# A change to a kernel

A Trainium2 kernel in Tile for eight cores. Each change is traced through the code before it is run; then its result is given, and at the end why.

## The reference

~~~python
import numpy as np
import jax
import jax.numpy as jnp
def _softmax(x, axis=-1):
    return jax.nn.softmax(x, axis=axis)
def _gelu(x):
    return jax.nn.gelu(x, approximate=True)
def _silu(x):
    return jax.nn.silu(x)
def _sigmoid(x):
    return jax.nn.sigmoid(x)
def _layernorm(x, axis=-1, eps=1e-05):
    m = jnp.mean(x, axis=axis, keepdims=True)
    v = jnp.var(x, axis=axis, keepdims=True)
    return (x - m) / jnp.sqrt(v + eps)
def _scatter_add(tgt, idx, src, axis=0):
    return tgt.at[idx].add(src)
def _segment_sum(src, seg, n):
    return jax.ops.segment_sum(src, seg, n)
kernel_name = 'mk_adj_resnorm_d1_adj_r2_8ebe4a'
def setup_float32(seed: int=0):
    np.random.seed(seed)
    _w = jnp.asarray
    def _rec_inputs():
        import jax
        import jax.numpy as jnp
        _gk = jax.random.key(0)
        x = -0.003407 + 1.001 * jax.random.normal(jax.random.fold_in(_gk, 1), (32, 256, 128), jnp.float32)
        _a = jax.random.bernoulli(jax.random.fold_in(_gk, 2), 0.0078125, (32, 256, 256))
        _a = jnp.logical_or(_a, jnp.swapaxes(_a, -1, -2))
        _a = jnp.logical_or(_a, jnp.eye(256, dtype=bool))
        _af = _a.astype(jnp.float32)
        _af = _af * jax.random.uniform(jax.random.fold_in(_gk, 3), (32, 256, 256), jnp.float32, 0.05, 0.999994)
        adj = _af
        return (x, adj)
    x, adj = _rec_inputs()
    def _L0_gnn_setup():
        import jax, jax.numpy as jnp
        import numpy as np
        LN_EPS = 1e-05
        def _layernorm(x, gamma, beta):
            mu = jnp.mean(x, axis=-1, keepdims=True)
            var = jnp.mean(jnp.square(x - mu), axis=-1, keepdims=True)
            return (x - mu) * jax.lax.rsqrt(var + LN_EPS) * gamma + beta
        key = jax.random.key(0)
        ks = jax.random.split(key, 10)
        B, N, D, O = (2, 256, 128, 128)
        node_features = jax.random.normal(ks[0], (B, N, D), dtype=jnp.float32)
        adjacency = jax.random.uniform(ks[1], (B, N, N), dtype=jnp.float32)
        s1 = 1.0 / np.sqrt(2 * D)
        s2 = 1.0 / np.sqrt(D + O)
        W1 = jax.random.uniform(ks[2], (2 * D, O), jnp.float32, -s1, s1)
        b1 = jax.random.uniform(ks[3], (O,), jnp.float32, -s1, s1)
        g1 = jnp.ones((O,), jnp.float32)
        be1 = jnp.zeros((O,), jnp.float32)
        W2 = jax.random.uniform(ks[4], (D + O, O), jnp.float32, -s2, s2)
        b2 = jax.random.uniform(ks[5], (O,), jnp.float32, -s2, s2)
        g2 = jnp.ones((O,), jnp.float32)
        be2 = jnp.zeros((O,), jnp.float32)
        return {'node_features': node_features, 'adjacency': adjacency, 'W1': W1, 'b1': b1, 'g1': g1, 'be1': be1, 'W2': W2, 'b2': b2, 'g2': g2, 'be2': be2}
    _L0_gnn_all = _L0_gnn_setup()
    _L0_gnn_in = {k: v for k, v in _L0_gnn_all.items() if k in ('W1', 'b1', 'g1', 'be1', 'W2', 'b2', 'g2', 'be2')}
    del _L0_gnn_all
    return {'x': x, 'adj': adj, 'L0_gnn_W1': _L0_gnn_in['W1'], 'L0_gnn_b1': _L0_gnn_in['b1'], 'L0_gnn_g1': _L0_gnn_in['g1'], 'L0_gnn_be1': _L0_gnn_in['be1'], 'L0_gnn_W2': _L0_gnn_in['W2'], 'L0_gnn_b2': _L0_gnn_in['b2'], 'L0_gnn_g2': _L0_gnn_in['g2'], 'L0_gnn_be2': _L0_gnn_in['be2']}
def reference_float32(x, adj, L0_gnn_W1, L0_gnn_b1, L0_gnn_g1, L0_gnn_be1, L0_gnn_W2, L0_gnn_b2, L0_gnn_g2, L0_gnn_be2):
    import jax
    import jax.numpy as jnp
    def _L0_gnn_ref(node_features, adjacency, W1, b1, g1, be1, W2, b2, g2, be2):
        import jax, jax.numpy as jnp
        import numpy as np
        LN_EPS = 1e-05
        def _layernorm(x, gamma, beta):
            mu = jnp.mean(x, axis=-1, keepdims=True)
            var = jnp.mean(jnp.square(x - mu), axis=-1, keepdims=True)
            return (x - mu) * jax.lax.rsqrt(var + LN_EPS) * gamma + beta
        B, N, D = node_features.shape
        m_j = jnp.einsum('bnd,do->bno', node_features, W1[:D])
        m_i = jnp.einsum('bnd,do->bno', node_features, W1[D:])
        pre = m_j[:, None, :, :] + m_i[:, :, None, :] + b1
        msg = jax.nn.gelu(_layernorm(pre, g1, be1), approximate=False)
        agg = jnp.einsum('bijo,bij->bio', msg, adjacency)
        upd_in = jnp.concatenate([node_features, agg], axis=-1)
        updated = _layernorm(upd_in @ W2 + b2, g2, be2)
        return updated
    x = _layernorm(x + _L0_gnn_ref(x, adj, L0_gnn_W1, L0_gnn_b1, L0_gnn_g1, L0_gnn_be1, L0_gnn_W2, L0_gnn_b2, L0_gnn_g2, L0_gnn_be2), axis=-1)
    return x
_drawn_inputs = setup_float32
def setup_float32(seed=0):
    import zlib
    import numpy as np
    out = dict(_drawn_inputs(seed))
    spreads = {'L0_gnn_g1': (1.0, 0.2),
     'L0_gnn_be1': (0.0, 0.1),
     'L0_gnn_g2': (1.0, 0.2),
     'L0_gnn_be2': (0.0, 0.1)}
    factors = {}
    for name, (base, spread) in spreads.items():
        noise = np.random.default_rng([zlib.crc32(name.encode()), seed]).standard_normal(out[name].shape)
        drawn = base * np.exp(spread * noise) if base else spread * noise
        out[name] = jnp.asarray(drawn.astype(out[name].dtype))
    for name, factor in factors.items():
        out[name] = (out[name] * factor).astype(out[name].dtype)
    return out
def setup_inputs():
    return {k: jnp.asarray(v).astype(jnp.bfloat16) for k, v in setup_float32(0).items()}
def reference(**inputs):
    out = reference_float32(**{k: v.astype(jnp.float32) for k, v in inputs.items()})
    return jax.tree.map(lambda v: v.astype(jnp.bfloat16), out)
~~~

## The kernel

This version passes the check below. Lines that stand in the diff are not repeated here, as marked.

~~~python
import ml_dtypes
import numpy as np
import concourse.bass as bass
import concourse.tile as tile
from concourse import mybir
F32 = mybir.dt.float32
BF16 = mybir.dt.bfloat16
F16 = mybir.dt.float16
I32 = mybir.dt.int32
U16 = mybir.dt.uint16
ALU = mybir.AluOpType
ACTF = mybir.ActivationFunctionType
AX = mybir.AxisListType
NG = 4
# ... lines 15 to 22 stand in the diff
    ax = ("core_a", "core_b", "hbm")
    return {"x": (ax, None, None), "adj": (ax, None, None)}
def _bcast(ap, n):
    return ap[None, :].broadcast_to([n, ap.shape[0]])
def kernel(tc: tile.TileContext, ins: dict, outs: list) -> None:
# ... lines 28 to 39 stand in the diff
    with (
        tc.sbuf_pool(name="const", bufs=1) as cp,
        tc.sbuf_pool(name="work", bufs=2) as wp,
        tc.psum_pool(name="ps", bufs=1) as pp,
# ... lines 44 to 82 stand in the diff
        nc.gpsimd.memset(brow[:], 0.0)
        mhalf = cp.tile([128, 2], F32, name="mhalf")
        nc.gpsimd.memset(mhalf[:], -0.5)
        quarter = cp.tile([128, 1], BF16, name="quarter")
        nc.gpsimd.memset(quarter[:], 0.25 / 128)
        onesb = cp.tile([128, 256], BF16, name="onesb")
        nc.vector.memset(onesb[:], 1.0)
        rank_e = cp.tile([128, OC], F32, name="rank_e")
# ... lines 91 to 109 stand in the diff
                for t in range(2):
                    nc.tensor.transpose(pat[:, jc, t * 128 : (t + 1) * 128], ad[:, t, jc::2], identb)
            mT = wp.tile([128, 2, 256], BF16, name=f"mT{tag}", bufs=bufs)
            nc.vector.tensor_scalar(mT[:], pat[:].bitcast(U16), 0.0, None, op0=ALU.not_equal)
            if cnt is not None:
                for t in range(2):
                    for jc in range(2):
                        cnt(t, jc, mT[:, jc, t * 128 : (t + 1) * 128])
            return mT
        def ranks(mT, bufs, tag, bank="ga"):
            pX = pp.tile([128, 2, 256], F32, name=bank, bufs=3)
            for t in range(2):
                for jc in range(2):
                    nc.tensor.matmul(pX[:, t], mT[:, jc, t * 128 : (t + 1) * 128], U[:, jc], start=(t == 0 and jc == 0), stop=(t == 1 and jc == 1))
            X = wp.tile([128, 2, 256], F32, name=f"X{tag}", bufs=bufs)
            nc.scalar.activation(X[:], pX[:], ACTF.Relu, scale=65536.0)
            Xh = X[:].rearrange("p t j -> p (t j)").bitcast(BF16).rearrange("p (t j b) -> p t j b", t=2, b=2)[:, :, :, 1]
            pXT = pp.tile([128, 2, 256], BF16, name=bank, bufs=3)
            for jc in range(2):
                for t in range(2):
                    nc.tensor.transpose(pXT[:, jc, t * 128 : (t + 1) * 128], Xh[:, t, jc::2], identb)
            XT = wp.tile([128, 2, 256], BF16, name=f"XT{tag}", bufs=bufs)
            nc.vector.tensor_copy(XT[:], pXT[:])
# ... lines 133 to 140 stand in the diff
                nc.tensor.matmul(
                    pcnt[:, g, t : t + 1], mT, onesb[:, 0:1], start=(g == 0 and t == 0 and jc == 0), stop=(g == NG - 1 and t == 1 and jc == 1)
                )
            return cnt
        MT = []
        def neg_mean(w, n, name):
            m = cp.tile([128, 2], F32, name=f"{name}_m")
            nc.vector.reduce_sum(m[0:n], w, axis=AX.X)
            nc.vector.tensor_scalar(m[0:n], m[0:n], -1.0 / 128, None, op0=ALU.mult)
            return m
        m1 = neg_mean(w1[:], 128, "w1")
        w1c = cp.tile([128, 2, 128], BF16, name="w1c")
        m1b = cp.tile([128, 1], F32, name="m1b")
        nc.vector.tensor_scalar(m1b[:], m1[:, 1:2], 2.0, None, op0=ALU.mult)
        nc.scalar.activation(w1c[:, 0], w1[:, 0], ACTF.Identity, bias=m1[:, 0:1])
        nc.scalar.activation(w1c[:, 1], w1[:, 1], ACTF.Identity, bias=m1b[:], scale=2.0)
        w1cg = cp.tile([128, 2, 128], BF16, name="w1cg")
        for h in range(2):
            nc.vector.scalar_tensor_tensor(w1cg[:, h], w1[:, h], m1[:, h : h + 1], vec["g1"][:], op0=ALU.add, op1=ALU.mult)
        def centred_row(out_c, out_g, k, gk, p):
            sm = cp.tile([64, 1], F32, name=f"{k}_s")
            nc.vector.reduce_sum(sm[p : p + 1], vec[k][p : p + 1], axis=AX.X)
            m = cp.tile([64, 1], F32, name=f"{k}_m")
            nc.vector.tensor_scalar(m[p : p + 1], sm[p : p + 1], -1.0 / 128, None, op0=ALU.mult)
# ... lines 165 to 175 stand in the diff
                nc.tensor.transpose(pxt[:, t * 128 : (t + 1) * 128], xg[:, t], identb)
            xt = wp.tile([128, 256], BF16, name=f"xt{tag}", bufs=bufs)
            nc.scalar.copy(xt[:], pxt[:])
            pmt = pp.tile([128, 2, 256], F32, name="ga", bufs=3)
            nc.tensor.matmul(pmt[:, 0], w1c[:, 0], xt[:], start=True, stop=False)
            nc.tensor.matmul(pmt[:, 1], w1c[:, 1], xt[:], start=False, stop=True)
            mt = wp.tile([128, 2, 256], BF16, name="mt")
            nc.scalar.copy(mt[:, 0].rearrange("o (p t) -> o t p", t=2), pmt[:, 0].rearrange("o (t p) -> o t p", t=2))
            nc.scalar.activation(mt[:, 1], pmt[:, 1], ACTF.Identity, bias=b1c2[:])
            sq = wp.tile([128, 2, 256], BF16, name="sq")
            nc.vector.tensor_tensor(sq[:], mt[:], mt[:], op=ALU.mult)
            psq = pp.tile([128, 2], F32, name="ga", bufs=3)
            for t in range(2):
                nc.tensor.matmul(psq[:, t : t + 1], sq[:, 1, t * 128 : (t + 1) * 128], quarter[:], start=(t == 0), stop=(t == 1))
            sqi = wp.tile([128, 2], F32, name="sqi")
            nc.scalar.copy(sqi[:], psq[:])
            pvar = pp.tile([128, 2, 256], F32, name="ga", bufs=3)
            for t in range(2):
                ts = slice(t * 128, (t + 1) * 128)
                nc.tensor.matmul(pvar[:, t], mt[:, 1, ts], mt[:, 0], start=(t == 0), stop=False)
                nc.tensor.matmul(pvar[:, t], onesb[:, 0:128], sq[:, 0], start=False, stop=(t == 1))
            var = wp.tile([128, 2, 256], BF16, name=f"var{tag}", bufs=bufs)
            for t in range(2):
# ... lines 199 to 214 stand in the diff
                nc.vector.tensor_scalar(S[:, k], XT, float((255 - k) * 65536), None, op0=ALU.is_equal)
            return S
        def top8(k1, k2, tag):
            kv = wp.tile([128, 2, 2, 8], F32, name=f"kv{tag}")
            for q, kk in ((0, k1), (1, k2)):
                for t in range(2):
                    nc.vector.max(out=kv[:, q, t], in_=kk[:, t])
            return kv
        def decode(kv, tag):
            kvi = wp.tile([128, 2, 2, 8], I32, name=f"kvi{tag}")
# ... lines 225 to 243 stand in the diff
            D = wp.tile([128, 2 * ns, 128], BF16, name=f"D{tag}", bufs=bufs)
            for t in range(2):
                nc.vector.tensor_tensor(
                    D[:, t * ns : (t + 1) * ns].rearrange("p k (a b) -> p k a b", b=2),
                    idt.rearrange("p (a b) -> p a b", b=2)[:, None].broadcast_to([128, ns, 64, 2]),
                    wb[:, t, 0:ns, None, :].broadcast_to([128, ns, 64, 2]),
                    op=ALU.mult,
                )
            return D
        def std_rows(std, tag, bufs):
# ... lines 254 to 260 stand in the diff
            for h in range(0, ns, 4):
                w = min(4, ns - h)
                c0 = t * ns + h
                pz = pp.tile([128, 4, 128], F32, name="pz", bufs=3)
                nc.tensor.matmul(pz[:, 0:w], identb, mr[:, t, 1][:, None, :].broadcast_to([128, w, 128]), start=True, stop=False)
                for kk in range(w):
                    for jc in range(2):
                        nc.tensor.matmul(pz[:, kk], S[:, h + kk, jc, ts], mr[:, jc, 0], start=False, stop=False)
                nc.tensor.matmul(pz[:, 0:w], stdt[:], be1blk[:, c0 : c0 + w, :], start=False, stop=True)
                msg = wp.tile([128, 4, 128], BF16, name=f"msg{tag}", bufs=4)
                for kk in range(w):
                    nc.scalar.activation(msg[:, kk], pz[:, kk], ACTF.Gelu, scale=rstd[:, c0 + kk : c0 + kk + 1])
                for kk in range(w):
                    k = h + kk
                    nc.tensor.matmul(pagg, msg[:, kk], D[:, c0 + kk], start=(start and k == 0), stop=(stop and last is None and k == ns - 1))
            if last is not None:
                nc.tensor.matmul(pagg, last[0], last[1][:, ts], start=False, stop=stop)
        G = [None] * NG
# ... lines 279 to 295 stand in the diff
        nc.tensor.matmul(poff[:, 0], upper, ov[:], start=True, stop=False)
        nc.tensor.matmul(poff[:, 0, :, 1], onesb[:, 0:128], ov[:, :, 0], start=False, stop=False)
        nc.tensor.matmul(poff[:, 1], onesb[:, 0:128], ov[:], start=False, stop=True)
        tot = cp.tile([128, NG], F32, name="tot")
        nc.vector.reduce_sum(tot[:], poff[:, 1], axis=AX.X)
        fl = cp.tile([128, 1], F32, name="fl")
        nc.vector.reduce_max(fl[:], tot[:], axis=AX.X)
        flag = cp.tile([128, 1], I32, name="flag")
        nc.vector.tensor_scalar(flag[:], fl[:], float(OC), None, op0=ALU.is_gt)
        nf = cp.tile([128, 1], F32, name="nf")
        nc.vector.tensor_scalar(nf[:], fl[:], float(OC), None, op0=ALU.is_le)
        identn = cp.tile([128, 128], BF16, name="identn")
        nc.vector.tensor_scalar(identn[:], identb, nf[:], None, op0=ALU.mult)
        offs = cp.tile([128, NG, 2], F16, name="offs")
        nc.vector.tensor_scalar(offs[:], poff[:, 0], 256.0, None, op0=ALU.min)
        noff = cp.tile([128, NG, 2], BF16, name="noff")
        nc.vector.tensor_scalar(noff[:], offs[:], -65536.0, None, op0=ALU.mult)
        half = cp.tile([128, NG, 2, 2], F16, name="half")
        nc.vector.tensor_scalar(half[:], ov[:, :, :, None].broadcast_to([128, NG, 2, 2]), 0.5, None, op0=ALU.mult)
        mid = cp.tile([128, NG, 2, 2], F16, name="mid")
        nc.vector.scalar_tensor_tensor(
            mid[:], half[:], -0.5, offs[:, :, :, None].broadcast_to([128, NG, 2, 2]), op0=ALU.add, op1=ALU.add
        )
        rank(1, "pz")
        rv = nc.values_load(flag[0:1, 0:1], min_val=0, max_val=1)
        with tc.If(rv > 0):
            with tc.For_i(0, NG, 1) as g:
                aF = wp.tile([128, 2, 256], BF16, name="aF", bufs=1)
                nc.vector.tensor_copy(aF[:], adjs[:, bass.ds(g, 1)].rearrange("p o t j -> p (o t) j"))
# ... lines 325 to 338 stand in the diff
                    kv = top8(k1, k2, "F")
                    for q, kk in ((0, k1), (1, k2)):
                        for t in range(2):
                            nc.vector.match_replace(out=kk[:, t], in_to_replace=kv[:, q, t], in_values=kk[:, t], imm_value=0.0)
# ... lines 343 to 389 stand in the diff
                for t in range(2):
                    nc.tensor.matmul(pov[:, jc], Xh[:, t, jc::2], A[:, 2 * g + t, 0:OC], start=(jc == 0 and t == 0), stop=False)
                    nc.tensor.matmul(pov[:, jc], noff[:, g, t : t + 1].broadcast_to([128, 128]), A[:, 2 * g + t, 0:OC], start=False, stop=False)
            for q, src in ((0, G[g]["var"]), (1, adjs[:, g])):
                for jc in range(2):
                    for t in range(2):
                        nc.tensor.matmul(pov[:, 2 + 2 * q + jc], src[:, t, jc::2], A[:, 2 * g + t, 0:OC], start=False, stop=(q == 1 and jc == 1 and t == 1))
            So = So_all[:, g]
            nc.vector.scalar_tensor_tensor(
                So[:, :, 0:OC], pov[:, 0:2], 1.0 / 65536, rank_e[:, None, :].broadcast_to([128, 2, OC]), op0=ALU.mult, op1=ALU.is_equal
            )
            prod = prod_all[:, g]
            nc.vector.tensor_tensor(
                prod[:, :, 0:OC].rearrange("p (q j) e -> p q j e", q=2),
                pov[:, 2:6].rearrange("p (q j) e -> p q j e", q=2),
                So[:, None, :, 0:OC].broadcast_to([128, 2, 2, OC]),
                op=ALU.mult,
            )
            pw = pp.tile([128, 2], F32, name="pov")
            for q in range(2):
                for jc in range(2):
                    nc.tensor.matmul(pw[:, q : q + 1], prod[:, 2 * q + jc], onesb[:, 0:1], start=(q == 0 and jc == 0), stop=(q == 1 and jc == 1))
            vo = wp.tile([128, 1], F32, name="vo")
            nc.vector.tensor_scalar(vo[:], pw[:, 0:1], EPS, None, op0=ALU.add)
            wo = wp.tile([128, 1], F32, name="wo")
            nc.vector.tensor_scalar(wo[:], pw[:, 1:2], nf[:], None, op0=ALU.mult)
            ro = wp.tile([128, 1], F32, name="ro")
            nc.gpsimd.tensor_tensor(ro[:], vo[:], mhalf[:, 0:1], op=ALU.pow)
            po = pp.tile([128, 128], F32, name="pov")
# ... lines 419 to 426 stand in the diff
            nc.scalar.activation(msgo[:], zo[:], ACTF.Gelu)
            pat = pp.tile([128, 256], BF16, name="pov")
            for t in range(2):
                nc.tensor.transpose(pat[:, t * 128 : (t + 1) * 128], A[:, 2 * g + t], identb)
            WA = wp.tile([128, 256], BF16, name="WA")
            nc.scalar.activation(WA[:], pat[:], ACTF.Copy, scale=wo[:])
            M[g].update(msgo=msgo, WA=WA)
        def msgs(g, ts=(0, 1), bank="pagg"):
            c = M[g]
            mr = G[g]["mr"]
            n = len(ts)
            pagg = pp.tile([128, n, 128], F32, name=bank)
            nc.tensor.matmul(pagg[:].rearrange("p t i -> p (t i)"), identb, aggx[:, g, ts[0] * 128 : (ts[-1] + 1) * 128], start=True, stop=False)
            for t in ts:
                messages(t, KS, c["S"], c["D"], mr, c["stdt"], c["rstd"], pagg[:, t - ts[0]], "M", False, t == ts[-1], last=(c["msgo"][:], c["WA"]))
# ... lines 442 to 453 stand in the diff
            pu = pp.tile([128, n, 256], F32, name="ga", bufs=3)
            ssq = wp.tile([128, n], F32, name=f"ssq{n}")
            junk = wp.tile([128, 128], F32, name="junk")
            s = wp.tile([128, n, 128], F32, name=f"s{n}")
            mv = wp.tile([128, n, 2], F32, name=f"mv{n}")
            osb = cp.tile([128, n, 128], BF16, name=f"osb{g}{ts[0]}")
            for q, t in enumerate(ts):
                nc.tensor.matmul(pu[:, q], xt[:, t * 128 : (t + 1) * 128], w2cg[:, 0].rearrange("p a b -> p (a b)"), start=(q == 0), stop=False)
                nc.tensor.matmul(pu[:, q], onesb[:, 0:128], brow[:].rearrange("p a b -> p (a b)"), start=False, stop=False)
            for q in range(n):
                nc.tensor.matmul(pu[:, q], aggt[:, q], w2cg[:, 1].rearrange("p a b -> p (a b)"), start=False, stop=(q == n - 1))
            for q in range(n):
                nc.scalar.activation(junk[:], pu[:, q, 0:128], ACTF.Square, scale=float(128 ** -0.5), accum_out=ssq[:, q : q + 1])
            r1 = wp.tile([128, n], F32, name=f"r1{n}")
            nc.vector.tensor_scalar(ssq[:], ssq[:], EPS, None, op0=ALU.add)
            nc.gpsimd.tensor_tensor(r1[:], ssq[:], mhalf[:, 0:n], op=ALU.pow)
            st6 = wp.tile([128, n, 6], F32, name=f"st6{n}")
            for q, t in enumerate(ts):
                nc.vector.scalar_tensor_tensor(
                    s[:, q], pu[:, q, 128:256], r1[:, q : q + 1], xbe2[:, g, t], op0=ALU.mult, op1=ALU.add
                )
                nc.vector.bn_stats(st6[:, q], s[:, q])
                nc.vector.bn_aggr(mv[:, q], st6[:, q])
            r3 = wp.tile([128, n], F32, name=f"r3{n}")
            nc.vector.tensor_scalar(r3[:], mv[:, :, 1], EPS, None, op0=ALU.add)
            nc.gpsimd.tensor_tensor(r3[:], r3[:], mhalf[:, 0:n], op=ALU.pow)
            for q in range(n):
                nc.vector.tensor_scalar(osb[:, q], s[:, q], mv[:, q, 0:1], r3[:, q : q + 1], op0=ALU.subtract, op1=ALU.mult)
            q = len(pieces)
            pieces.append((g, ts))
            inc = cc.remote_dma_broadcast_einops(
                every[g][:, :, ts[0] : ts[-1] + 1], osb[:], remote_sem=cc.sems[q], repeat="R p t f -> S p R t f"
# ... lines 486 to 504 stand in the diff
                step[0](*step[1:])
            for q, (g, ts) in enumerate(pieces):
                cc.wait_inc(cc.sems[q], incs[q], acquire=[every[g][:, :, ts[0] : ts[-1] + 1]])
        ovw = out.rearrange("(r g) (p t) d -> g p r (t d)", g=NG, t=2)
        for g in range(NG):
            nc.sync.dma_start(ovw[g], every[g][:].rearrange("p r t d -> p r (t d)"))
~~~

## The check

Each version is built for the chip and then run in the instruction-level simulator with its race detector on. The run must end, and the outputs must be finite and agree with the reference within bounds. A version can fail by a data race, a semaphore race, a deadlock, NaN or inf, wrong values, a read of memory that it has not written, or a refusal by the build. The simulator fills memory that was never written with NaN and refuses most reads of bytes that still belong to an earlier tile. Tile gives a tile its slot at its first write; tiles of one tag take their slots in the order in which the code first writes them, while other ready work may be reordered; a deadlock over slots is found when the kernel is built. The race detector takes semaphore waits and drains, with what follows from them, as order. Queue order serves between TensorE's matmuls and transposes, except in the row-tile case below; on another engine it does not order a compute instruction's write after an earlier compute instruction's read, whatever the distance. It also counts as data races, when nothing orders them, two engines on one PSUM bank and 32-partition quadrant, reads included; two matmuls from different row tiles of one tiling mode into one bank and quadrant; and two Pool instructions in which different Q7 cores both read or both write the same 16 partitions, the cores being counted from each operand's start partition. A wait on an engine's compute instruction covers its earlier compute instructions. Most reads of SBUF or PSUM bytes last written under another tensor's name are refused, padding included.

## Change 1, to the kernel above

~~~diff
--- before.py
+++ after.py
@@ -15,8 +15,6 @@
 KS = 8
 OC = 64
 NS = 2 * KS
-NB = NS + 1
-ONE = 32
 EPS = 1e-5
 MAGIC = 0x5F3759DF
 def input_shard_spec():
@@ -28,12 +26,11 @@
     nc = tc.nc
     x, adj = ins["x"], ins["adj"]
     out = outs[0]
-    cb = np.zeros((128, 256 + OC + NB), np.float32)
+    cb = np.zeros((128, 256 + OC + NS), np.float32)
     cb[:, 0:128] = np.eye(128)
     cb[:, 128:256] = np.triu(np.ones((128, 128)), 1)
     cb[:, 256 : 256 + OC] = np.arange(OC)
     cb[0:NS, 256 + OC : 256 + OC + NS] = np.eye(NS)
-    cb[ONE, 256 + OC :] = 1.0
     cbd = nc.inline_tensor(cb.astype(ml_dtypes.bfloat16), name="consts_b")
     u = 255.0 * np.eye(256) - np.triu(np.ones((256, 256)), 1)
     cud = nc.inline_tensor(u.astype(ml_dtypes.bfloat16).reshape(128, 2, 256), name="consts_u")
@@ -44,39 +41,39 @@
     ):
         xs = cp.tile([128, NG, 2, 128], BF16, name="xs")
         adjs = cp.tile([128, NG, 2, 256], BF16, name="adjs")
-        ch = cp.tile([128, 256 + OC + NB], BF16, name="ch")
+        ch = cp.tile([128, 256 + OC + NS], BF16, name="ch")
         U = cp.tile([128, 2, 256], BF16, name="U")
         w1 = cp.tile([128, 2, 128], BF16, name="w1")
         w2 = cp.tile([128, 2, 128], BF16, name="w2")
         vec = {}
-        for k, rows in (("g1", 128), ("b1", 64), ("be1", 128), ("g2", 128), ("be2", 128), ("b2", 1)):
+        for k, rows in (("g1", 128), ("b1", 1), ("be1", 128), ("g2", 128), ("be2", 128), ("b2", 1)):
             vec[k] = cp.tile([rows, 128], BF16, name=f"v_{k}")
-        def load_adj(eng, g):
-            eng.dma_start(adjs[:, g], adj[g].rearrange("(p t) j -> p t j", t=2))
-        def load_vec(eng, k):
-            eng.dma_start(vec[k][:], _bcast(ins[f"L0_gnn_{k}"], vec[k].shape[0]))
         b1col = cp.tile([128, 1], BF16, name="b1col")
-        load_adj(nc.sync, 0)
+        warm = cp.tile([128, 1], F32, name="warm")
+        def load_adj(g):
+            nc.sync.dma_start(adjs[:, g], adj[g].rearrange("(p t) j -> p t j", t=2))
+        def load_vec(k):
+            nc.sync.dma_start(vec[k][:], _bcast(ins[f"L0_gnn_{k}"], vec[k].shape[0]))
+        load_adj(0)
         nc.scalar.dma_start(w1[:], ins["L0_gnn_W1"].rearrange("(t p) o -> p t o", p=128))
         nc.sync.dma_start(ch[:], cbd[:])
         nc.scalar.dma_start(xs[:, 0:2], x[0:2].rearrange("g (p t) d -> p g t d", t=2))
         nc.sync.dma_start(U[:], cud[:])
-        load_vec(nc.scalar, "g1")
-        load_adj(nc.sync, 1)
-        nc.scalar.dma_start(b1col[:], ins["L0_gnn_b1"].rearrange("(p o) -> p o", o=1))
-        load_adj(nc.sync, 2)
-        load_adj(nc.sync, 3)
-        load_vec(nc.gpsimd, "b1")
-        load_vec(nc.gpsimd, "be1")
+        load_vec("be1")
+        load_adj(1)
+        nc.sync.dma_start(b1col[:], ins["L0_gnn_b1"].rearrange("(p o) -> p o", o=1))
+        load_vec("g1")
+        load_adj(2)
+        load_adj(3)
+        load_vec("b1")
         nc.sync.dma_start(xs[:, 2:4], x[2:4].rearrange("g (p t) d -> p g t d", t=2))
         nc.sync.dma_start(w2[:], ins["L0_gnn_W2"].rearrange("(t p) o -> p t o", p=128))
         for k in ("b2", "g2", "be2"):
-            load_vec(nc.sync, k)
+            load_vec(k)
         identb = ch[:, 0:128]
         upper = ch[:, 128:256]
         iota_e = ch[:, 256 : 256 + OC]
         sel = ch[:, 256 + OC :]
-        warm = cp.tile([128, 1], F32, name="warm")
         nc.vector.memset(warm[:], 0.0)
         nc.scalar.activation(warm[:], warm[:], ACTF.Gelu)
         brow = cp.tile([128, 2, 128], BF16, name="brow")
@@ -91,19 +88,24 @@
         nc.vector.tensor_scalar(rank_e[:], iota_e, -1.0, 255.0 - KS, op0=ALU.mult, op1=ALU.add)
         aggx = cp.tile([128, NG, 256], BF16, name="aggx")
         nc.vector.memset(aggx[:], 0.0)
-        rowv = cp.tile([64, 128], BF16, name="rowv")
-        nc.vector.memset(rowv[:], 0.0)
+        b1row = cp.tile([128, 128], BF16, name="b1row")
+        nc.vector.memset(b1row[:], 0.0)
         A = cp.tile([128, 2 * NG, 128], BF16, name="A")
         nc.gpsimd.memset(A[:, :, OC:], 0.0)
         So_all = cp.tile([128, NG, 2, 128], BF16, name="So_all")
         nc.gpsimd.memset(So_all[:, :, :, OC:], 0.0)
         prod_all = cp.tile([128, NG, 4, 128], BF16, name="prod_all")
         nc.gpsimd.memset(prod_all[:, :, :, OC:], 0.0)
-        be1blk = cp.tile([128, NB, 128], BF16, name="be1blk")
+        be1blk = cp.tile([128, NS, 128], BF16, name="be1blk")
         nc.vector.memset(be1blk[:], 0.0)
         stds = cp.tile([128, NG, 128], BF16, name="stds")
         nc.vector.memset(stds[:], 0.0)
-        nc.vector.memset(stds[:, :, ONE : ONE + 1], 1.0)
+        nc.gpsimd.tensor_tensor(
+            be1blk[0:NS],
+            sel[0:NS, :, None].broadcast_to([NS, NS, 128]),
+            vec["be1"][0:NS, None, :].broadcast_to([NS, NS, 128]),
+            op=ALU.mult,
+        )
         def edges(ad, bufs, tag, cnt=None):
             pat = pp.tile([128, 2, 256], BF16, name="pz", bufs=3)
             for jc in range(2):
@@ -133,8 +135,8 @@
             return X, Xh, XT
         def keys(X, bits, bufs, tag):
             k = wp.tile([128, 2, 256], F32, name=tag, bufs=bufs)
-            nc.gpsimd.tensor_tensor(k[:], X[:], bits.bitcast(U16), op=ALU.add)
-            return k
+            i = nc.gpsimd.tensor_tensor(k[:], X[:], bits.bitcast(U16), op=ALU.add)
+            return k, i
         pcnt = pp.tile([128, NG, 2], F32, name="pov")
         def counter(g):
             def cnt(t, jc, mT):
@@ -165,11 +167,12 @@
             if out_c is not None:
                 nc.vector.tensor_scalar(out_c, vec[k][p : p + 1], m[p : p + 1], None, op0=ALU.add)
             nc.vector.scalar_tensor_tensor(out_g, vec[k][p : p + 1], m[p : p + 1], vec[gk][p : p + 1], op0=ALU.add, op1=ALU.mult)
-        pb1 = pp.tile([128, 1], F32, name="ga", bufs=3)
-        nc.tensor.matmul(pb1[:], onesb[:, 0:128], b1col[:], start=True, stop=True)
         b1c2 = cp.tile([128, 1], F32, name="b1c2")
-        nc.vector.scalar_tensor_tensor(b1c2[:], pb1[:], -1.0 / 128, b1col[:], op0=ALU.mult, op1=ALU.add)
-        nc.vector.tensor_scalar(b1c2[:], b1c2[:], 2.0, None, op0=ALU.mult)
+        def bias_col():
+            pb1 = pp.tile([128, 1], F32, name="ga", bufs=3)
+            nc.tensor.matmul(pb1[:], onesb[:, 0:128], b1col[:], start=True, stop=True)
+            nc.vector.scalar_tensor_tensor(b1c2[:], pb1[:], -1.0 / 128, b1col[:], op0=ALU.mult, op1=ALU.add)
+            nc.vector.tensor_scalar(b1c2[:], b1c2[:], 2.0, None, op0=ALU.mult)
         def proj(xg, bufs, tag):
             pxt = pp.tile([128, 256], BF16, name="ga", bufs=3)
             for t in range(2):
@@ -199,16 +202,17 @@
                 nc.scalar.activation(var[:, t], pvar[:, t], ACTF.Relu, scale=1.0 / 128, bias=sqi[:, t : t + 1])
             pmr = pp.tile([128, 2, 256], F32, name="ga", bufs=3)
             for t in range(2):
-                nc.tensor.matmul(pmr[:, t], xt[:, t * 128 : (t + 1) * 128], w1cg[:].rearrange("p a b -> p (a b)"), start=(t == 0), stop=(t == 1))
+                nc.tensor.matmul(pmr[:, t], xt[:, t * 128 : (t + 1) * 128], w1cg[:].rearrange("p a b -> p (a b)"), start=(t == 0), stop=False)
+                nc.tensor.matmul(pmr[:, t, 128:256], onesb[:, 0:128], b1row[:], start=False, stop=(t == 1))
             mr = wp.tile([128, 2, 2, 128], BF16, name=f"mr{tag}", bufs=bufs)
             nc.scalar.copy(mr[:].rearrange("p a b c -> p a (b c)"), pmr[:])
             return dict(xt=xt, mr=mr, var=var)
         def rank(g, bank="ga"):
             X, Xh, XT = ranks(MT[g], NG, "", bank)
-            G[g] = dict(X=X, Xh=Xh, XT=XT, k1=keys(X, adjs[:, g], NG, "k1"))
+            G[g] = dict(X=X, Xh=Xh, XT=XT, k1=keys(X, adjs[:, g], NG, "k1")[0])
         def prep(g):
             G[g].update(proj(xs[:, g], NG, ""))
-            G[g]["k2"] = keys(G[g]["X"], G[g]["var"][:], NG, "k2")
+            G[g]["k2"], G[g]["k2i"] = keys(G[g]["X"], G[g]["var"][:], NG, "k2")
         def select(XT, ns, tag, bufs):
             S = wp.tile([128, ns, 2, 256], BF16, name=tag, bufs=bufs)
             for k in range(ns):
@@ -225,19 +229,22 @@
             nc.vector.tensor_copy(kvi[:], kv[:])
             low = kvi[:].rearrange("p q t k -> p (q t k)").bitcast(BF16).rearrange("p (q t k b) -> p q t k b", q=2, t=2, b=2)
             return low[:, 0, :, :, 0], low[:, 1, :, :, 0]
-        def rsqrt(ve, n, tag):
+        def rsqrt(ve, n, tag, half_std):
             yi = wp.tile([128, n], I32, name=f"yi{tag}")
             nc.vector.tensor_scalar(yi[:], ve.bitcast(I32), 1, None, op0=ALU.logical_shift_right)
             nc.vector.tensor_scalar(yi[:], yi[:], -1.0, float(MAGIC), op0=ALU.mult, op1=ALU.add)
             y = yi[:].bitcast(F32)
+            h = wp.tile([128, n], F32, name=f"nh{tag}")[:]
+            nc.vector.scalar_tensor_tensor(h, ve, 0.5, y, op0=ALU.mult, op1=ALU.mult)
             for it in range(2):
-                a = wp.tile([128, n], F32, name=f"na{tag}")
-                nc.vector.tensor_tensor(a[:], y, y, op=ALU.mult)
-                nc.vector.scalar_tensor_tensor(a[:], a[:], -0.5, ve, op0=ALU.mult, op1=ALU.mult)
+                r = wp.tile([128, n], F32, name=f"nr{tag}{it}")
+                nc.vector.tensor_tensor(r[:], h, y, op=ALU.mult)
+                h2 = half_std if it else wp.tile([128, n], F32, name=f"nh{tag}{it}")[:]
+                si = nc.vector.scalar_tensor_tensor(h2, r[:], -1.5, h, op0=ALU.add, op1=ALU.mult)
                 y2 = wp.tile([128, n], F32, name=f"ny{tag}{it}")
-                nc.vector.scalar_tensor_tensor(y2[:], a[:], 1.5, y, op0=ALU.add, op1=ALU.mult)
-                y = y2[:]
-            return y2
+                nc.vector.scalar_tensor_tensor(y2[:], r[:], -1.5, y, op0=ALU.add, op1=ALU.mult)
+                y, h = y2[:], h2
+            return y2, si
         def diag(idt, w2, ns, tag, bufs):
             wb = wp.tile([128, 2, 8, 2], BF16, name=f"wb{tag}")
             nc.vector.tensor_copy(wb[:], w2[:, :, :, None].broadcast_to([128, 2, 8, 2]))
@@ -254,7 +261,7 @@
             pst = pp.tile([128, 128], BF16, name="pov")
             nc.tensor.transpose(pst[:], std, identb)
             stdt = wp.tile([128, 128], BF16, name=f"stdt{tag}", bufs=bufs)
-            nc.vector.tensor_copy(stdt[:], pst[:])
+            nc.vector.tensor_scalar(stdt[:], pst[:], 2.0, None, op0=ALU.mult)
             return stdt
         def messages(t, ns, S, D, mr, stdt, rstd, pagg, tag, start, stop, last=None):
             ts = slice(t * 128, (t + 1) * 128)
@@ -279,17 +286,11 @@
         MT.append(edges(adjs[:, 0], NG, "", counter(0)))
         MT.append(edges(adjs[:, 1], NG, "", counter(1)))
         rank(0, "pz")
+        bias_col()
         prep(0)
         MT.append(edges(adjs[:, 2], NG, "", counter(2)))
         MT.append(edges(adjs[:, 3], NG, "", counter(3)))
-        nc.vector.tensor_copy(rowv[0:NS], vec["be1"][0:NS])
-        centred_row(None, rowv[ONE : ONE + 1], "b1", "g1", ONE)
-        nc.gpsimd.tensor_tensor(
-            be1blk[0:64],
-            sel[0:64, :, None].broadcast_to([64, NB, 128]),
-            rowv[:, None, :].broadcast_to([64, NB, 128]),
-            op=ALU.mult,
-        )
+        centred_row(None, b1row[0:1], "b1", "g1", 0)
         ov = cp.tile([128, NG, 2], BF16, name="ov")
         nc.vector.tensor_scalar(ov[:], pcnt[:], -float(KS), 0.0, op0=ALU.add, op1=ALU.max)
         poff = pp.tile([128, 2, NG, 2], F32, name="pov")
@@ -325,14 +326,13 @@
                 xF = wp.tile([128, 2, 128], BF16, name="xF", bufs=1)
                 nc.vector.tensor_copy(xF[:], xs[:, bass.ds(g, 1)].rearrange("p o t j -> p (o t) j"))
                 X, _, XT = ranks(edges(aF[:], 1, "F"), 1, "F")
-                k1 = keys(X, aF[:], 1, "k1F")
+                k1, _ = keys(X, aF[:], 1, "k1F")
                 c = proj(xF, 1, "F")
-                k2 = keys(X, c["var"][:], 1, "k2F")
+                k2, _ = keys(X, c["var"][:], 1, "k2F")
                 acc = wp.tile([128, 256], F32, name="accF", bufs=1)
                 nc.vector.memset(acc[:], 0.0)
                 std = wp.tile([128, 128], BF16, name="stdF", bufs=1)
                 nc.vector.memset(std[:], 0.0)
-                nc.vector.memset(std[:, ONE : ONE + 1], 1.0)
                 with tc.For_i(0, 32, 1):
                     S = select(XT[:], 8, "SF", 1)
                     nc.vector.tensor_scalar(XT[:], XT[:], 8.0 * 65536, None, op0=ALU.add)
@@ -343,47 +343,58 @@
                     w2f, v = decode(kv, "F")
                     ve = wp.tile([128, 16], F32, name="veF")
                     nc.vector.tensor_scalar(ve[:], v.rearrange("p t k -> p (t k)"), EPS, None, op0=ALU.add)
-                    rstd = rsqrt(ve[:], 16, "F")
+                    rstd, _ = rsqrt(ve[:], 16, "F", std[:, 0:16])
                     D = diag(identb, w2f, 8, "F", 1)
-                    nc.vector.tensor_tensor(std[:, 0:16], ve[:], rstd[:], op=ALU.mult)
                     stdt = std_rows(std[:], "F", 1)
                     pagg = pp.tile([128, 256], F32, name="pagg")
                     for t in range(2):
                         messages(t, 8, S, D, c["mr"], stdt, rstd, pagg[:, t * 128 : (t + 1) * 128], "F", t == 0, t == 1)
                     nc.vector.tensor_tensor(acc[:], acc[:], pagg[:], op=ALU.add)
                 nc.vector.tensor_copy(aggx[:, bass.ds(g, 1)].rearrange("p o f -> p (o f)"), acc[:])
-        E4 = [128, 2 * NG, OC // 2, 2]
-        dd = cp.tile([128, 2 * NG, OC], F16, name="dd")
-        nc.vector.tensor_tensor(
-            dd[:].rearrange("p c (a b) -> p c a b", b=2),
-            iota_e.rearrange("p (a b) -> p a b", b=2)[:, None].broadcast_to(E4),
-            mid[:].rearrange("p g t b -> p (g t) b")[:, :, None, :].broadcast_to(E4),
-            op=ALU.subtract,
-        )
-        dsq = cp.tile([128, 2 * NG, OC], BF16, name="dsq")
-        nc.vector.tensor_tensor(dsq[:], dd[:], dd[:], op=ALU.mult)
-        hsq = cp.tile([128, NG, 2, 2], BF16, name="hsq")
-        nc.vector.tensor_tensor(hsq[:], half[:], half[:], op=ALU.mult)
-        nc.vector.tensor_tensor(
-            A[:, :, 0:OC].rearrange("p c (a b) -> p c a b", b=2), dsq[:].rearrange("p c (a b) -> p c a b", b=2), hsq[:].rearrange("p g t b -> p (g t) b")[:, :, None, :].broadcast_to(E4), op=ALU.is_lt
-        )
+        def overflow_lists():
+            E4 = [128, 2 * NG, OC // 2, 2]
+            dd = cp.tile([128, 2 * NG, OC], F16, name="dd")
+            nc.vector.tensor_tensor(
+                dd[:].rearrange("p c (a b) -> p c a b", b=2),
+                iota_e.rearrange("p (a b) -> p a b", b=2)[:, None].broadcast_to(E4),
+                mid[:].rearrange("p g t b -> p (g t) b")[:, :, None, :].broadcast_to(E4),
+                op=ALU.subtract,
+            )
+            dsq = cp.tile([128, 2 * NG, OC], BF16, name="dsq")
+            nc.vector.tensor_tensor(dsq[:], dd[:], dd[:], op=ALU.mult)
+            hsq = cp.tile([128, NG, 2, 2], BF16, name="hsq")
+            nc.vector.tensor_tensor(hsq[:], half[:], half[:], op=ALU.mult)
+            nc.vector.tensor_tensor(
+                A[:, :, 0:OC].rearrange("p c (a b) -> p c a b", b=2), dsq[:].rearrange("p c (a b) -> p c a b", b=2), hsq[:].rearrange("p g t b -> p (g t) b")[:, :, None, :].broadcast_to(E4), op=ALU.is_lt
+            )
         w2cg = cp.tile([128, 2, 2, 128], BF16, name="w2cg")
         xbe2 = cp.tile([128, NG, 2, 128], F32, name="xbe2")
-        M = {("S", 0): select(G[0]["XT"][:], KS, "S", 2)}
+        M = {}
+        def late():
+            centred_row(brow[0:1, 0], brow[0:1, 1], "b2", "g2", 0)
+            m2 = neg_mean(w2[:], 128, "w2")
+            for h in range(2):
+                nc.scalar.activation(w2cg[:, h, 0], w2[:, h], ACTF.Identity, bias=m2[:, h : h + 1])
+                nc.vector.scalar_tensor_tensor(w2cg[:, h, 1], w2[:, h], m2[:, h : h + 1], vec["g2"][:], op0=ALU.add, op1=ALU.mult)
         def pre(g):
             mr = G[g]["mr"]
             kv = top8(G[g]["k1"], G[g]["k2"], "M")
             w2f, v = decode(kv, "M")
             ve = wp.tile([128, NS], F32, name="ve")
             nc.vector.tensor_scalar(ve[:].rearrange("p (t k) -> p t k", t=2), v[:, :, 0:KS], EPS, None, op0=ALU.add)
-            rstd = rsqrt(ve[:], NS, "M")
-            si = nc.vector.tensor_tensor(stds[:, g, 0:NS], ve[:], rstd[:], op=ALU.mult)
+            rstd, si = rsqrt(ve[:], NS, "M", stds[:, g, 0:NS])
             stdt = std_rows(stds[:, g], "M", 2)
-            D = diag(identn[:], w2f, KS, "M", 2)
+            if g == 0:
+                M["S", 0] = select(G[0]["XT"][:], KS, "S", 2)
+            with tc.issue_after(si.ins):
+                D = diag(identn[:], w2f, KS, "M", 2)
+                if g == 0:
+                    overflow_lists()
+                if g + 1 < NG:
+                    M["S", g + 1] = select(G[g + 1]["XT"][:], KS, "S", 2)
+                if g == 0:
+                    late()
             M[g] = dict(S=M.pop(("S", g)), D=D, stdt=stdt, rstd=rstd)
-            if g + 1 < NG:
-                with tc.issue_after(si.ins):
-                    M["S", g + 1] = select(G[g + 1]["XT"][:], KS, "S", 2)
             Xh = G[g]["Xh"]
             pov = pp.tile([128, 6, OC], F32, name="pov")
             for jc in range(2):
@@ -419,8 +430,7 @@
             for jc in range(2):
                 nc.tensor.matmul(po[:], So[:, jc], mr[:, jc, 0], start=(jc == 0), stop=False)
             for t in range(2):
-                nc.tensor.matmul(po[:], A[:, 2 * g + t], mr[:, t, 1], start=False, stop=False)
-            nc.tensor.matmul(po[:], stdt[:], be1blk[:, NS], start=False, stop=True)
+                nc.tensor.matmul(po[:], A[:, 2 * g + t], mr[:, t, 1], start=False, stop=(t == 1))
             zo = wp.tile([128, 128], F32, name="zo")
             nc.vector.scalar_tensor_tensor(zo[:], po[:], ro[:], vec["be1"][:], op0=ALU.mult, op1=ALU.add)
             msgo = wp.tile([128, 128], BF16, name="msgo")
@@ -442,12 +452,6 @@
             aggt = wp.tile([128, n, 128], BF16, name=f"aggt{n}")
             nc.scalar.copy(aggt[:], pagg[:])
             c["aggt", ts[0]] = aggt
-        def late():
-            centred_row(brow[0:1, 0], brow[0:1, 1], "b2", "g2", 0)
-            m2 = neg_mean(w2[:], 128, "w2")
-            for h in range(2):
-                nc.scalar.activation(w2cg[:, h, 0], w2[:, h], ACTF.Identity, bias=m2[:, h : h + 1])
-                nc.vector.scalar_tensor_tensor(w2cg[:, h, 1], w2[:, h], m2[:, h : h + 1], vec["g2"][:], op0=ALU.add, op1=ALU.mult)
         def update(g, ts=(0, 1)):
             xt, aggt = G[g]["xt"], M[g]["aggt", ts[0]]
             n = len(ts)
@@ -486,19 +490,21 @@
             )
             incs.append(inc)
         def residual():
-            nc.gpsimd.tensor_tensor(
-                xbe2[:].rearrange("p g t d -> p (g t) d"),
-                xs[:].rearrange("p g t d -> p (g t) d"),
-                vec["be2"][:, None, :].broadcast_to([128, 2 * NG, 128]),
-                op=ALU.add,
-            )
+            with tc.issue_after(G[2]["k2i"].ins):
+                for h in range(2):
+                    nc.gpsimd.tensor_tensor(
+                        xbe2[:, 2 * h : 2 * h + 2].rearrange("p g t d -> p (g t) d"),
+                        xs[:, 2 * h : 2 * h + 2].rearrange("p g t d -> p (g t) d"),
+                        vec["be2"][:, None, :].broadcast_to([128, NG, 128]),
+                        op=ALU.add,
+                    )
         pieces, incs = [], []
         every = [cp.tile([128, 8, 2, 128], BF16, name=f"every{g}") for g in range(NG)]
         with tc.collective(
             replica_groups=[list(range(8))], shared_outs=[e[:] for e in every], sems=NG + 1
         ) as cc:
             for step in (
-                (prep, 1), (pre, 0), (late,), (rank, 2), (prep, 2), (residual,), (pre, 1), (msgs, 0), (update, 0),
+                (prep, 1), (pre, 0), (rank, 2), (prep, 2), (residual,), (pre, 1), (msgs, 0), (update, 0),
                 (rank, 3), (prep, 3), (pre, 2), (msgs, 1), (update, 1), (pre, 3), (msgs, 2), (update, 2),
                 (msgs, 3, (0,)), (msgs, 3, (1,), "pov"), (update, 3, (0,)), (update, 3, (1,)),
             ):
~~~

### Trace

1. Hunk by hunk.
- Constants: `NB` and `ONE` go; `cb`/`ch` lose one column and the row of ones.
- Loads: `vec["b1"]` shrinks to one row; four DMAs move to `nc.sync`; `warm` is allocated earlier.
- `rowv` is replaced by `b1row` [128,128]; `be1blk` has NS=16 blocks, filled early by Pool; the ones column in `stds` goes.
- `keys` returns a pair. `bias_col` becomes a function.
- `proj`: a further matmul of `onesb` with `b1row` into `pmr[:, t, 128:256]`, tag "ga".
- `rsqrt`: coupled iteration with new tags `nh*`, `nr*`; it writes half the std. `std_rows` doubles.
- Prologue: `centred_row(None, b1row[0:1], "b1", "g1", 0)` after `prep(0)`.
- F path: new return values, no ones column.
- `overflow_lists`, `late` and the selects move into `pre`, under `issue_after`.
- `po` loses its `be1blk[:, NS]` matmul.
- `residual` is split into two Pool adds behind `k2i`.

2. Constants and `be1blk`. `sel = ch[:, 256 + OC :]` has 16 columns. The Pool op reads `sel[0:NS, :, None]` as [16,16,128] and `vec["be1"][0:NS]`, all from partition 0. `be1` has 128 rows loaded. Block k holds be1 in row k only. Readers use `be1blk[:, c0 : c0 + w, :]`; the last trip is t=1, h=4, c0=12, w=4, ending at 16. Rows 16 to 127 come from the Vector memset, which Tile orders before the Pool write. Closed.

3. Loads. `_bcast(ins["L0_gnn_b1"], 1)` gives [1,128], matching the tile. The only reader is `centred_row` with p=0, and its `sm`/`m` tiles are [64,1]. `vec["g1"][0:1]` starts in the same quadrant. The memset that writes `warm` still precedes its activation. Closed.

4. `rsqrt`. Let y0 be the seed and h0 = 0.5·ve·y0. Does the sign survive (r − 1.5)?
- Trip 0: r = h0·y0 ≈ 0.5; h1 = −h0(1.5−r), y1 = −y0(1.5−r), both negative.
- Trip 1: r = h1·y1 is positive; the second negative factor makes h2 and y2 positive.
Thus y2 ≈ 1/√ve and h2 ≈ √ve/2. `half_std` is written only at `it` = 1, and `std_rows` multiplies by 2.0. In trip 0 the tag is `nhM0`, apart from `nhM`. In the F path `std[:, 0:16]` follows the full memset of `std`. The doubled read is PSUM to SBUF on Vector, with a bf16 SBUF output, which is legal. Closed.

5. PSUM flags in `pmr`. The tile is 2·256·4 = 2048 bytes, one bank. At t=0 the first matmul has start=True and writes columns 0 to 255; the `b1row` matmul adds to 128:256. At t=1 the bits of columns 256 to 511 are clear, so the first matmul overwrites and the second adds; stop is on the very last. The Trainium skill's PSUM page states exactly this rule of overwriting on a clear bit and adding on a set one. Operands: lhsT `onesb[:, 0:128]`, K=128; rhs `b1row`, N=128; the result is the column sum of `b1row` on every partition. Rows 1 to 127 are zero, so row 0 is broadcast. The arithmetic is right provided row 0 holds the centred b1.

6. Who writes `b1row[0:1]` before each read? The writers are `nc.vector.memset(b1row[:], 0.0)` and the later `centred_row`. The order in the code is:
`rank(0, "pz")`, `bias_col()`, `prep(0)`, `edges` 2, `edges` 3, `centred_row(None, b1row[0:1], "b1", "g1", 0)`.
`prep(0)` calls `proj(xs[:, 0], ...)`, which emits the `b1row` matmul and the copy into `mr`. At that point the only earlier writer is the memset. Dependencies follow the traced order: the matmul waits for the memset, and `centred_row` is a write after that read. Reordering of ready work cannot cross this edge. So the matmul for g=0 adds zeros.
- g=0: `mr[:, :, 1]` lacks b1·g1.
- g=1: `prep(1)` is in the step list, after `centred_row`; b1 is present.
- g=3: `prep(3)` likewise has it.
- The F path comes later and has it too.

7. Does anything restore b1 for g=0? Formerly the ones column of `stds` times row ONE of `be1blk` added b1 in `messages`, after `centred_row` was traced, and `be1blk[:, NS]` did so for `po`. Both are gone. `messages` now adds only `mr[:, t, 1]`, `mr[:, jc, 0]` and std·be1. `po` takes b1 solely through `A` times `mr[:, t, 1]`. The variance still includes b1 through `b1c2`, so it is not consistent with the numerator. Nothing restores it.

8. Is the error large enough? b1 is uniform in ±1/16, rms 0.036. `pre` has variance about 2·128·0.0013 = 0.33, std 0.58, so the missing shift is about 0.06 after normalising. Gelu's mean slope is 0.5; a row has about 5 edges of mean weight 0.52, summing coherently to 2.6: about 0.08 per feature in agg. Through W2 this gives √128·0.036·0.08 ≈ 0.033 against an update std near 0.65, or 5%. After the residual norm it is about 0.035 rms, with peaks above 0.1, in one graph of four on every core. That is well beyond bf16 rounding of values of order one (about 0.004 relative). The bounds themselves are not printed, so some margin of doubt remains. All values stay finite.

9. `bias_col` and `keys`. `b1c2` is written before `prep(0)` reads it. `scalar_tensor_tensor` has one PSUM tensor and one SBUF tensor, within Vector's limit. All five callers of `keys` unpack or index the pair. Closed.

10. `pre` and slots. At g=0 `M["S", 0]` is set before the `pop`; at g=1 it was set in `pre(0)`. "S" has bufs=2: S0, S1, then S2 in `pre(1)` waits for `msgs(0)` to release S0. `msgs(0)` needs only g=0 data (S0, D0, its std and rank rows, `msgo`, `WA`), none of which depends on S2 or on what the NoSync edges hold behind `si`. No cycle is visible. `overflow_lists` writes `A` before the `pov` matmuls of `pre(0)` read it; `late` writes `w2cg` and `brow` before `update(0)`. Closed.

11. `residual`. `prep(2)` precedes it, so `k2i` exists. Its halves cover g 0:2 and 2:4, each 4 rows of 128 against the [128, NG, 128] broadcast. Every operand starts at partition 0, so Q7 core k stays on its own 16 partitions. Closed.

12. Weighing. One fault stands: the `b1row` matmul of `prep(0)` is traced before the row is filled, certain on every schedule. It reads initialised zeros, so it is no unwritten read, and Tile orders the accesses, so it is no race. The forecast is finite but wrong values in graph 0 of each core, subject only to how loose the bounds are.

Verdict before the run: it gives wrong values (chance of passing: 17 in 100).

### Result

The version gave wrong values.

~~~text
AssertionError: relative error 2.053708e-02 > 2e-2
assert 0.02053708315251455 < 0.02
~~~

## Trying a fix

Steps 6 and 7 found this fault: `prep(0)` reads `b1row` before `centred_row` fills it. The relative error 2.053708e-02 against 2e-2 fits step 8's estimate for one graph in four. The row must be written before `prep(0)`; moving the call supplies that.

~~~diff
--- before.py
+++ after.py
@@ -288,8 +288,8 @@
         rank(0, "pz")
         bias_col()
+        centred_row(None, b1row[0:1], "b1", "g1", 0)
         prep(0)
         MT.append(edges(adjs[:, 2], NG, "", counter(2)))
         MT.append(edges(adjs[:, 3], NG, "", counter(3)))
-        centred_row(None, b1row[0:1], "b1", "g1", 0)
         ov = cp.tile([128, NG, 2], BF16, name="ov")
         nc.vector.tensor_scalar(ov[:], pcnt[:], -float(KS), 0.0, op0=ALU.add, op1=ALU.max)
~~~

The matmul of `prep(0)` now follows the Vector write of row 0, so graph 0 gets its centred b1 like the others. The moved call needs only loaded vectors and its own `cp` tiles, takes no PSUM slot and adds no space. The remaining risk is the margin: the failing error lay just above the bound, so a second, smaller loss of accuracy could still hide beneath it. The coupled iteration checks out in step 4, which makes that unlikely. Chance of passing: 92 in 100.

The patched version was refused by the build.

~~~text
(TensorTensor: I-211)Source Kernel "test_kernel:timed_kernel"File "kernel.py",line 138 [INTERNAL_ERROR] [NCC_IBIR766] Instruction I-211 (TensorTensor) cannot run on engine Pool: the Pool engine does not support a mixed int/float TensorTensor (in0=float32, in1=uint16). This is an instruction-specific engine requirement. Please check if the opcode is allowed to run on this engine with this exact instruction configuration. - Please open a support ticket at https:/issues/new. You may also be able to obtain more information using the 'XLA_IR_DEBUG' and 'XLA_HLO_DEBUG' environment variables.
~~~

### A second try, on top of the first

The run reports no values, so it neither confirms nor refutes the first cause. The unpatched version reached the value comparison without this refusal, so likely the first fault is gone and this one was hidden behind it. The message names line 138, a TensorTensor on Pool with in0=float32 and in1=uint16. That fits `keys`, the only printed Pool op of that mix: `X` is an F32 tile and `bits.bitcast(U16)` is the second input. Change 1 rewrote the line only to return the instruction; operands and engine were the same before. A repair must give Pool two float32 inputs and keep `k2i` a Pool instruction for `residual`. So Vector first converts the bits into `k`, and Pool adds `X` in place. The other printed Pool adds, multiplies and powers take float inputs only.

~~~diff
--- before.py
+++ after.py
@@ -136,5 +136,6 @@
         def keys(X, bits, bufs, tag):
             k = wp.tile([128, 2, 256], F32, name=tag, bufs=bufs)
-            i = nc.gpsimd.tensor_tensor(k[:], X[:], bits.bitcast(U16), op=ALU.add)
+            nc.vector.tensor_copy(k[:], bits.bitcast(U16))
+            i = nc.gpsimd.tensor_tensor(k[:], X[:], k[:], op=ALU.add)
             return k, i
         pcnt = pp.tile([128, NG, 2], F32, name="pov")
~~~

Every uint16 value is exact in float32, and the rank times 65536 plus the bits stays below 2^24, so the keys keep their values. The add is in place with matching elements, all operands start at partition 0, and Tile orders the Vector write before it. No tile or slot is added. The new risks are the changed schedule, a further refusal by the build, and the value margin, which the last run did not report. Chance of passing: 84 in 100.

The patched version passed the check.

The passing run confirms both patches together; it was not run on a chip. The first patch cures the late write. The second adds a Vector pass before the Pool add of `keys`, so that add also waits for Vector. In the second try, "A repair must give Pool two float32 inputs" is too strict: the message bars only the mix of an integer and a float input on Pool. "hidden behind it" does not hold: the kernel before the change passed with the same mixed add and the unpatched version reached the value comparison with it, which the printed lines do not explain. No run tested the move alone to the end.

## Why change 1 failed

Dependencies follow the order in which accesses are traced, a rule of the Tile model; a row zeroed by a memset is a valid but wrong source for a reader traced before the real write. Before the change, the b1·g1 term reached graph 0's numerator only in `messages` and in the `po` matmul, both traced after `centred_row`; the variance had b1 through `b1c2`, then as now. A chip would compute the same wrong sums, since the order is built into the program (not run).

The second rule comes from the build's own message: as it puts it, the Pool engine does not support a mixed int/float TensorTensor, here the add in `keys` with in0=float32 and in1=uint16. The add in `keys` had that mix before the change as well, so change 1 did not bring it in. Converting the bits to float32 on Vector first meets the rule, and the add keeps its values because the sums stay below 2^24. Why the earlier versions were not refused for it is not shown.

The trace in hindsight. The forecast was right. Step 6 decided it by listing the prologue's calls in order, and step 7 showed that nothing restores b1.

Step 8's "well beyond bf16 rounding" is true but gives no margin against the bound: its own estimate of 0.035 rms in one graph of four averages to about 0.0175 over the output, and the message shows 0.0205 against 0.02, a failure by under 3%. The step did admit that the bounds were not printed.

Step 9 is false in "All five callers of `keys`": the printed code has four, one in `rank`, one in `prep` and two in the F path; all four unpack or index the pair. The step closed `keys` on its return value and did not look at its dtypes, float32 with uint16 on Pool, which the build refused in the first try.

Step 10's finding of no slot cycle is borne out by the patched version, which passed. One of its reasons is false: `D0`, and through `overflow_lists` the `A` behind `WA`, are themselves traced inside `with tc.issue_after(si.ins)` of `pre(0)`; this is harmless, as they only follow that `si`. Step 1 is also inexact: the select of `M["S", 0]` stands before that block, and the select of `g + 1` was already in `pre` under `issue_after`.

To carry over. When a bias term moves from a late matmul into an earlier helper, list every call of that helper, the prologue's included, and check that the row's real write, not only its zeroing memset, is traced before the first call.
